# A change to a kernel

A Trainium2 kernel in raw Bass. Each change is traced through the code before it is run; then its result is given, and at the end why.

## The inputs

From the reference program:

~~~python
kernel_name = 'mk_cond_resid_d2_seqx_r2_5c0246'
~~~

The reference program's inputs, by name, type and shape:

~~~text
x: float32 [64, 128, 512]
cond_1024: float32 [64, 512]
L0_cond_W_f: float32 [512, 512]
L0_cond_b_f: float32 [512]
L0_cond_W_i: float32 [512, 512]
L0_cond_b_i: float32 [512]
L0_cond_W_h: float32 [512, 512]
L0_cond_b_h: float32 [512]
L1_cond_W_z: float32 [512, 512]
L1_cond_U_z: float32 [512, 512]
L1_cond_C_z: float32 [512, 512]
L1_cond_b_z: float32 [512]
L1_cond_W_r: float32 [512, 512]
L1_cond_U_r: float32 [512, 512]
L1_cond_C_r: float32 [512, 512]
L1_cond_b_r: float32 [512]
L1_cond_W: float32 [512, 512]
L1_cond_U: float32 [512, 512]
L1_cond_C: float32 [512, 512]
L1_cond_b: float32 [512]
~~~

## The kernel

This version passes the check below. Parts that the changes do not touch are left out, as marked.

~~~python
from contextlib import ExitStack
import concourse.bass as bass
from concourse import mybir
# ... lines 4 to 9 stand in the diff
AX = mybir.AxisListType
P = 128
KT = 4
B = 64
T = 128
NCH = 16
BC = B // NCH
TC = T // NCH
# ... lines 18 to 23 stand in the diff
JOINT = T - 2 * TC
LAST = (3, 6, 7)
PRODUCTS = ((0, 0), (1, 0), (0, 1))
def build(nc, x, cond, w1, b1, w2, u2, c2, b2, out):
    ctx = ExitStack()
    with ctx:
        def sb(name, n, dt=F32):
# ... lines 31 to 61 stand in the diff
        hn, Hst = two_each[0:2], two_each[2:4]
        xbuf = [raw01[:, 2048:4096], ST[:, 0:2048], raw01[:, 0:2048]]
        HL, RL = (sb(n, 2 * KT * B, F16)[:, :].rearrange("p (e s b) -> p e s b", e=KT, s=2) for n in ("HL", "RL"))
        hhi, hlo, rhi, rlo = HL[:, :, 0], HL[:, :, 1], RL[:, :, 0], RL[:, :, 1]
# ... lines 66 to 73 stand in the diff
            return d_x[c % 3], 16 * (c // 3 + (c % 3 > 0))
        def by_k(a):
            return a.rearrange("p (k n) -> p k n", k=KT)
# ... lines 77 to 92 stand in the diff
        s_ones, s_mask, s_lzero = sem("ones"), sem("mask"), sem("lzero")
# ... lines 94 to 111 stand in the diff
        s_rh, s_pr, s_zh, s_pz, s_ch, s_pc = (sem(n) for n in ("r_high", "prer_", "z_high", "prez_", "c_high", "preh_"))
        s_r, s_rhi, s_rf, s_rlo = (sem(n) for n in ("r", "rhi", "rf_", "rlo"))
        s_zc, s_z, s_zch, s_hh, s_t1 = (sem(n) for n in ("zc_", "z", "zch", "hh", "t1_"))
        s_hhi, s_H, s_hlo, s_hn, s_y = (sem(n) for n in ("hhi", "H", "hlo", "hn_", "y"))
        def pair_order(q):
            if q == 0:
                return ((0, 0), (0, 1), (1, 0), (1, 1), (2, 0), (2, 1))
# ... lines 119 to 128 stand in the diff
        def emptied(i):
# ... lines 130 to 135 stand in the diff
                e.wait_ge(*emptied(place[group] - 8))
        def slot(n):
            return slice((n % 2) * 512, (n % 2 + 1) * 512)
        def segments(n):
# ... lines 140 to 170 stand in the diff
        @block.sync
        def _(sp):
            def load_w1(i):
                g, half = W1_ORDER[i]
                sp.dma_start(half256(stage_k(g), half), half256(by_k(staged[g]), half)).then_inc(d_w1[i], 16)
            def load_stage(n):
                sp.dma_start(stage_at(n), staged[n]).then_inc(d_stage[n], 16)
            load_w1(0)
            for i, k in enumerate((0, 2)):
                sp.dma_start(xbuf[0][:, k * 512:(k + 2) * 512], x[0][:, k * 512:(k + 2) * 512]).then_inc(d_x0[i], 16)
            load_w1(1)
            sp.dma_start(B1, b1).then_inc(d_b1, 16)
            for i in range(2, 6):
                load_w1(i)
            sp.dma_start(CT, cond).then_inc(d_cond, 16)
# ... lines 186 to 194 stand in the diff
                    if c + 2 < NCH:
                        sp.wait_ge(s_px, 2 * c)
                        sp.dma_start(xbuf[(c + 2) % 3], x[c + 2]).then_inc(d_x[(c + 2) % 3], 16)
# ... lines 198 to 231 stand in the diff
                    sp.wait_ge(s_y, TC * (j + 1))
                    sp.dma_start(out[j], raw[j % 4]).then_inc(d_out[j % 4], 16)
                    if j + 4 < NCH:
                        sp.wait_ge(d_out[j % 4], 16 * (j // 4 + 1))
                        load_x1(j + 4)
                else:
                    for i, tt in enumerate(LAST):
                        a = LAST[i - 1] + 1 if i else 0
                        sp.wait_ge(s_y, TC * j + tt + 1)
                        sp.dma_start(out[j].rearrange("p (t n) -> p t n", t=TC)[:, a:tt + 1],
                                     YL[:, a:tt + 1].rearrange("p t e b -> p t (e b)")).then_inc(d_last[tt], 16)
            for j in range(NCH - 5, NCH - 1):
                sp.wait_ge(d_out[j % 4], 16 * (j // 4 + 1))
            for tt in LAST:
                sp.wait_ge(d_last[tt], 16)
        @block.scalar
        def _(act):
# ... lines 249 to 255 stand in the diff
                act.activation(XS[:, 0, 0, k:k + 2], by_k(xbuf[0])[:, k:k + 2], ACT.Copy).then_inc(s_x0hi, 1)
            for i in range(1, 6):
                w1_hi(i)
            def x_hi(c):
                act.wait_ge(*x_landed(c))
# ... lines 261 to 275 stand in the diff
                    e = n % KT
                    if n == 0:
                        act.wait_ge(d_b1, 16)
                    act.wait_ge(s_mm[0], n + 1)
# ... lines 280 to 315 left out
            for q in range(NQ):
# ... lines 317 to 324 left out
                if q < NQ - 1:
# ... lines 326 to 353 stand in the diff
                    act.wait_ge(s_pr, 2 * t + h + 1)
                    act.activation(two(rg, h), two(rg, h), ACT.Sigmoid).then_inc(s_r, 1)
                act.wait_ge(s_pz, t + 1)
                act.activation(zc, zg, ACT.Sigmoid, scale=-1.0).then_inc(s_zc, 1)
# ... lines 358 to 362 left out
                if t >= 2:
# ... lines 364 to 375 stand in the diff
            dve.memset(Hst[1], 0.0).then_inc(s_Hzero, 1)
# ... lines 377 to 383 stand in the diff
                dve.wait_ge(s_x0hi, i + 1)
                dve.tensor_tensor(XS[:, 0, 1, k:k + 2], by_k(xbuf[0])[:, k:k + 2], XF[:, 0, 0, k:k + 2],
                                  ALU.subtract).then_inc(s_x0lo, 1)
# ... lines 387 to 426 left out
            def finish(q):
# ... lines 428 to 435 left out
                if h == 0 and c >= 2:
                    dve.wait_ge(d_x1d[c % 2], 16 * (c // 2))
                dve.wait_ge(s_scanh, 2 * q + 2)
                dve.wait_ge(s_px, q + 1)
                o = x1c[c % 2].rearrange("p (j r t) -> p r j t", j=NCH, t=TC)[:, h * 8:(h + 1) * 8]
                g, v = (w.rearrange("p (r j t) -> p r j t", r=8, j=NCH) for w in (Gb[q % 2], Eb))
                dve.tensor_tensor(o, g, v, ALU.add).then_inc(s_x1, 1)
# ... lines 443 to 481 stand in the diff
                dve.wait_ge(s_cmm, C_ORDER.index(g) + 1)
                for e in range(KT):
# ... lines 484 to 544 stand in the diff
                w = 2 * B if joint else B
# ... lines 546 to 558 stand in the diff
                j, tt = divmod(t, TC)
# ... lines 560 to 598 left out
                dve.tensor_tensor(Hn, t1, zc, ALU.add).then_inc(s_H, 1)
                if t < T - 1:
                    dve.wait_ge(s_hhi, 2 * t + 2)
                    dve.wait_ge(s_H, t + 1)
                    dve.tensor_tensor(hlo, Hn, hhi, ALU.subtract).then_inc(s_hlo, 1)
# ... lines 604 to 609 stand in the diff
                              raw[(NCH - 1) % 4].rearrange("p (c e b t) -> p t e c b", c=NCH, e=KT, t=TC)[:, TC - 1],
                              hn[(T - 1) % 2].rearrange("p e (c b) -> p e c b", c=NCH), ALU.add).then_inc(s_y, 1)
        @block.tensor
        def _(pe):
# ... lines 614 to 617 left out
            def condition(g):
                b, n = bank("v", g), C_STAGE[g]
                s = stage_k(n)
                pe.wait_ge(d_cond, 16)
                pe.wait_ge(d_stage[n], 16)
                wait_bank(pe, "v", g)
                for e in range(KT):
                    for k in range(KT):
                        op = pe.matmul(ps[b][:, e * B:(e + 1) * B], s[:, k, e * P:(e + 1) * P], CT[:, k, :],
                                       start=k == 0, stop=k == KT - 1)
# ... lines 628 to 635 stand in the diff
                    wait_bank(pe, g, 2 * q + a)
                    for n in range(12):
                        (wp, xp), k = PRODUCTS[n // KT], n % KT
                        if c == 0 and a == 0:
                            if n == 0:
                                pe.wait_ge(s_w1hi, 3 * h + g + 1)
                            if n == KT:
                                pe.wait_ge(s_w1lo, 3 * h + g + 1)
# ... lines 644 to 647 left out
                        if c and h == 0 and i == 0 and n == 0:
# ... lines 649 to 683 stand in the diff
                for kk in (0, 1):
                    if s_hi is not None:
# ... lines 686 to 696 stand in the diff
                per = 2 * B if joint else B
                split = banks[0] != banks[1]
                for e in range(KT):
                    for k in range(KT):
# ... lines 701 to 707 stand in the diff
            for t in range(T):
                fill = fills_of_step(t)
                joint = t < JOINT
                if t == 0:
                    for b in range(5):
                        pe.wait_ge(*emptied(max(m for m in range(len(groups)) if m % 8 == b)))
# ... lines 714 to 735 left out
                for item in fill[LOOK:]:
                    project(*item)
        @block.gpsimd
        def _(pool):
            pool.memset(MK, 1.0).then_inc(s_ones, 1)
# ... lines 741 to 752 stand in the diff
                if t:
                    pool.wait_ge(s_H, t)
                else:
# ... lines 756 to 776 stand in the diff
# ... lines 777 to 779 left out
    tile = lambda w: np.ascontiguousarray(w.reshape(KT, P, 512).transpose(1, 0, 2).reshape(P, KT * 512))
    bias = lambda *b: np.ascontiguousarray(np.stack([v.reshape(KT, P) for v in b]).transpose(2, 0, 1))
# ... lines 782 to 803 left out
~~~

## The check

Each version is built for the chip and then run in the instruction-level simulator with its race detector on. The run must end, and the outputs must be finite and agree with the reference within bounds. A version can fail by a data race, a semaphore race, a deadlock, NaN or inf, wrong values, a read of memory that it has not written, or a refusal by the build. The simulator fills memory that was never written with NaN and refuses most reads of bytes that still belong to an earlier tile.

## Change 1, to the kernel above

~~~diff
--- before.py
+++ after.py
@@ -4,6 +4,7 @@
 F32 = mybir.dt.float32
 F32R = mybir.dt.float32r
 F16 = mybir.dt.float16
+BF16 = mybir.dt.bfloat16
 I32 = mybir.dt.int32
 ALU = mybir.AluOpType
 ACT = mybir.ActivationFunctionType
@@ -18,6 +19,9 @@
 NQ = 2 * NCH
 EPS = 1e-8
 HS = 2.0 ** 14
+EXPONENT = 0x7F800000
+FLOOR = 2.0 ** -90
+EARLY = NCH - 2
 LOOK = 4
 FILL = 18
 WARM = 14
@@ -31,31 +35,40 @@
             return ctx.enter_context(nc.sbuf_tensor(name, [P, n], dt))
         def sem(name):
             return ctx.enter_context(nc.semaphore(name))
+        w2d = nc.dram_tensor("w2_scratch", [3, P, 2 * KT * 512], F16, kind="Internal").ap()
         x1d = nc.dram_tensor("x1_scratch", [NCH, P, NCH, KT * TC * BC], F32, kind="Internal").ap()
-        W = sb("W", 2 * 3 * KT * 512, F32R)[:, :].rearrange("p (h g k n) -> p h g k n", h=2, g=3, k=KT)
+        w_at = -(-nc.sbuf_base // 32) * 32
+        W = sb("W", 3 * 2 * KT * 512, F32R)[:, :].rearrange("p (g h k n) -> p g h k n", g=3, h=2, k=KT)
+        WF = W.bitcast(F32)
+        xs_at = -(-nc.sbuf_base // 32) * 32
         XS = sb("XS", 2 * 2 * KT * 512, F32R)[:, :].rearrange("p (s h k n) -> p s h k n", s=2, h=2, k=KT)
-        XF, WF = XS.bitcast(F32), W.bitcast(F32)
-        U = sb("U", 2 * 3 * KT * 512, F16)[:, :].rearrange("p (h g k n) -> p h g k n", h=2, g=3, k=KT)
+        XF = XS.bitcast(F32)
+        U = sb("U", 3 * 2 * KT * 512, F16)[:, :].rearrange("p (g h k n) -> p g h k n", g=3, h=2, k=KT)
+        def over(name, offset, n, dt=F32):
+            return nc.alloc_sbuf_tensor_at(name, [P, n], dt, offset=offset)[:, :]
         raw01 = sb("raw01", 2 * 2048)
         AR = sb("AR", 16640)
-        raw = [raw01[:, 0:2048], raw01[:, 2048:4096], AR[:, 12288:14336], AR[:, 14336:16384]]
+        stage = [AR[:, 12288:14336], AR[:, 14336:16384]]
+        raw = [stage[0], raw01[:, 0:2048], raw01[:, 2048:4096], over("raw3", xs_at + 8192, 2048)]
         x1c = [AR[:, 0:2048], AR[:, 2048:4096]]
         Fb = [AR[:, 4096:5120], AR[:, 5120:6144]]
         Ib = [AR[:, 6144:7168], AR[:, 7168:8192]]
         Gb = [AR[:, 8192:9216], AR[:, 9216:10240]]
         Eb = AR[:, 10240:11264]
         MK = AR[:, 11264:11776]
-        stage = [AR[:, 12288:14336], AR[:, 14336:16384]]
-        XP = [AR[:, 6144 * i:6144 * (i + 1)].rearrange("p (g e n) -> p g e n", g=3, e=KT) for i in range(2)]
-        YL = AR[:, 0:2048].rearrange("p (t e b) -> p t e b", t=TC, e=KT)
+        W2 = over("W2", w_at, 12288, F16).rearrange("p (i h k n) -> p i h k n", i=3, h=2, k=KT)
+        XB = [a.rearrange("p (h k n) -> p h k n", h=2, k=KT) for a in (stage[1].bitcast(F16), over("XB1", xs_at, 4096, F16))]
+        XP = [a.rearrange("p (g e n) -> p g e n", g=3, e=KT) for a in (over("XP0", w_at + 24576, 6144), AR[:, 0:6144])]
+        YL = AR[:, 6144:8192].rearrange("p (t e b) -> p t e b", t=TC, e=KT)
+        junk = sb("junk", 1024, BF16)[:, :]
         Lb = sb("Lb", 8 * 129)[:, :]
         Ls = Lb.rearrange("p (s t) -> p s t", t=129)
         CT = sb("CT", KT * B)[:, :].rearrange("p (k b) -> p k b", k=KT)
         B1 = sb("B1", 12)[:, :].rearrange("p (g e) -> p g e", g=3)
         B2 = sb("B2", 12)[:, :].rearrange("p (g e) -> p g e", g=3)
         V = sb("V", 12 * B)[:, :].rearrange("p (g e b) -> p g e b", g=3, e=KT)
-        am, mx, ag = sb("am", 6), sb("mx", 4), sb("ag", 4)
-        ee, er, su, du = sb("ee", 4), sb("er", 4), sb("su", 4), sb("du", 4)
+        mx, ag, ee, er, up, dn = (sb(n, 8) for n in ("mx", "ag", "ee", "er", "up", "dn"))
+        xm, dx1 = sb("xm", NQ), sb("dx1", 6)
         ST = sb("ST", 10 * KT * B)
         (rg, zg, hg, rf, zc, t1, *two_each) = [ST[:, i * KT * B:(i + 1) * KT * B].rearrange("p (e b) -> p e b", e=KT)
                                                for i in range(10)]
@@ -66,8 +79,11 @@
         ps = [ctx.enter_context(nc.psum_tensor(f"ps{i}", [P, 512], F32)) for i in range(8)]
         W1F, W1I, W1H, UZ, UR, UH, CR, CZ, WR, WZ, CH, WH = range(12)
         staged = [*w1, *u2, c2[1], c2[0], w2[1], w2[0], c2[2], w2[2]]
+        STAGE = {W1F: 0, W1I: 1, WR: 0, WZ: 1, WH: 0, UZ: 1, UR: 0, UH: 1, CR: 0, CZ: 1, CH: 0}
+        SPLIT = (WR, WZ, WH, UZ, UR, UH)
+        X1A, X1B = 6, 7
         def stage_at(n):
-            return x1c[0] if n in (W1H, CH) else stage[0] if n == WH else stage[n % 2]
+            return x1c[0] if n == W1H else stage[STAGE[n]]
         def stage_k(n):
             return stage_at(n).rearrange("p (k n) -> p k n", k=KT)
         def x_landed(c):
@@ -77,16 +93,23 @@
         def half256(a, half):
             return a[:, :, half * 256:(half + 1) * 256]
         W1_ORDER = [(g, half) for half in range(2) for g in range(3)]
-        C_ORDER = (1, 0, 2)
-        C_STAGE = {1: CR, 0: CZ, 2: CH}
+        C_ORDER = (1, 2, 0)
+        C_STAGE = {1: CR, 2: CH, 0: CZ}
+        C_PAIR = {25: 1, 28: 2, 29: 0}
         W2_ORDER = (1, 0, 2)
-        W2_STAGE = {1: WR, 0: WZ, 2: WH}
+        def split_place(r):
+            return U[:, r] if r < 3 else U[:, SPLIT[r] - UZ]
+        def scale(i):
+            return slice(i, i + 1)
         d_w1 = [sem(f"d_w1_{i}") for i in range(6)]
         d_x0 = [sem("d_x0_0"), sem("d_x0_1")]
         d_x = [sem(f"d_x_{i}") for i in range(3)]
         d_b1, d_cond, d_b2 = sem("d_b1"), sem("d_cond"), sem("d_b2")
         d_stage = {n: sem(f"d_stage_{n}") for n in range(3, 12)}
+        d_w2s = [sem(f"d_w2s_{i}") for i in range(3)]
+        d_w2 = [sem(f"d_w2_{i}") for i in range(3)]
         d_x1d = [sem("d_x1d_0"), sem("d_x1d_1")]
+        d_x1e = sem("d_x1e")
         d_x1r = [sem(f"d_x1r_{i}") for i in range(4)]
         d_out = [sem(f"d_out_{i}") for i in range(4)]
         d_last = {tt: sem(f"d_last_{tt}") for tt in LAST}
@@ -94,18 +117,18 @@
         s_hzero, s_Hzero = sem("hl_zero"), sem("h_zero")
         s_w1hi, s_w1lo, s_x0hi, s_x0lo = sem("w1hi"), sem("w1lo"), sem("x0hi"), sem("x0lo")
         s_xhi, s_xlo = sem("xhi"), sem("xlo")
-        s_umax, s_mx, s_uall, s_uexp, s_ufloor, s_udown, s_urec, s_uup = (sem(n) for n in (
-            "u_max", "u_mx", "u_all", "u_exp", "u_floor", "u_down", "u_rec", "u_up"))
-        s_uhi, s_ulo = sem("uhi"), sem("ulo")
+        s_max, s_all, s_exp, s_inv, s_up, s_dn = (sem(n) for n in ("max", "all", "exp", "inv", "up", "dn"))
+        s_xm, s_dx1 = sem("x1_abs"), sem("dx1")
+        s_shi, s_slo = sem("split_hi"), sem("split_lo")
         s_mm = [sem(f"mm{g}") for g in range(3)]
         s_sig = [sem("sig_f"), sem("sig_i")]
         s_gs, s_fe, s_ni, s_lnf, s_lng = (sem(n) for n in ("gs", "fe", "ni", "ln_f", "ln_g"))
         s_scanl, s_arg, s_expl, s_exps = (sem(n) for n in ("scan_l", "arg", "exp_l", "exp_s"))
         s_s, s_scanh, s_h0, s_px, s_x1 = (sem(n) for n in ("s", "scan_h", "h0", "plus_x", "x1"))
         s_cmm, s_v = sem("c_mm"), sem("v")
-        s_w2hi, s_w2lo = sem("w2hi"), sem("w2lo")
         s_ehi, s_elo = sem("early_hi"), sem("early_lo")
-        s_lasthi, s_lastlo, s_copy = sem("last_hi"), sem("last_lo"), sem("x1copy")
+        s_lasthi, s_lastlo = sem("last_hi"), sem("last_lo")
+        s_pa, s_xpa, s_pb, s_xpb = sem("prj_a"), sem("xp_a"), sem("prj_b"), sem("xp_b")
         s_x1hi, s_x1lo = sem("x1hi"), sem("x1lo")
         s_prj, s_xp = sem("prj"), sem("xp")
         s_R, s_Z, s_C = sem("R"), sem("Z"), sem("C")
@@ -119,10 +142,10 @@
             return ((0, 0), (1, 0), (0, 1), (1, 1), (2, 0), (2, 1))
         groups = []
         for q in range(NQ):
-            if q == NQ - 1:
-                groups.append(("v", 1))
+            if q in C_PAIR:
+                groups.append(("v", C_PAIR[q]))
             groups += [(g, 2 * q + a) for g, a in pair_order(q)]
-        groups += [("v", 0), ("v", 2)]
+        groups += [("a", i) for i in range(12)] + [("b", i) for i in range(3)]
         place = {group: i for i, group in enumerate(groups)}
         def bank(*group):
             return place[group] % 8
@@ -130,6 +153,8 @@
             kind, n = groups[i]
             if kind == "v":
                 return s_v, C_ORDER.index(n) + 1
+            if kind in ("a", "b"):
+                return (s_xpa, n + 1) if kind == "a" else (s_xpb, KT * (n + 1))
             return (s_ni if kind == 2 else s_sig[kind]), n + 1
         def wait_bank(e, *group):
             if place[group] >= 8:
@@ -140,31 +165,30 @@
             return range(4 * (n % 2), 4 * (n % 2) + 4)
         R, C, Z, PB = (0, 1), (2, 3), 4, (5, 6, 7)
         def fills(j, part=None):
-            order = ((0, 0), (0, 1), (1, 0)) if j == 0 else PRODUCTS
-            return [(j, part, g, e, n % KT, *order[n // KT], n) for g in W2_ORDER for e in range(KT) for n in range(3 * KT)]
+            return [(j, part, g, e, n % KT, *PRODUCTS[n // KT], n) for g in W2_ORDER for e in range(KT) for n in range(3 * KT)]
         def fills_of_step(t):
             j, tt = divmod(t, TC)
             todo = fills(NCH - 1, 0) if j == NCH - 2 else fills(NCH - 1, 1) if j == NCH - 1 else fills(j + 1)
             per = 2 * FILL if j == NCH - 1 else FILL
             return todo[per * tt:per * (tt + 1)]
         def number(j, part, g, e):
-            return 12 * (j + (part or 0)) + KT * W2_ORDER.index(g) + e
+            return 12 * (j - 1 + (part or 0)) + KT * W2_ORDER.index(g) + e
         def xp_ready(t, g):
             j, tt = divmod(t, TC)
             return number(j, 2 * tt // TC if j == NCH - 1 else None, g, KT - 1) + 1
-        def columns(part):
-            steps = TC if part is None else TC // 2
-            return slice((part or 0) * steps * B, ((part or 0) + 1) * steps * B)
-        def x1_cols(a, j, e, tag):
-            v = a.rearrange("p (t c b) -> p t c b", t=TC, c=NCH)
-            return v[:, :, 0:NCH - 1] if tag == "early" else v
-        def raw_cols(j, e, tag):
-            v = raw[j % 4].rearrange("p (c e b t) -> p e t c b", c=NCH, e=KT, t=TC)[:, e]
-            return v[:, :, 0:NCH - 1] if tag == "early" else v
-        def last_cols(a):
-            return a.rearrange("p k (t c b) -> p k t c b", t=TC, c=NCH)[:, :, :, NCH - 1]
-        def last_src(j):
-            return x1c[1][:, j * 128:(j + 1) * 128].rearrange("p (e b t) -> p e t b", e=KT, t=TC)
+        def steps_of(part):
+            return slice(0, TC) if part is None else slice(part * TC // 2, (part + 1) * TC // 2)
+        CE = EARLY * BC
+        def by_step(a, n):
+            return a.rearrange("p (n t) -> p t n", n=n)
+        def raw_e(j, e):
+            return raw[j % 4].rearrange("p (c e n) -> p e c n", c=NCH, e=KT)[:, e]
+        def xb_e(j, h, e):
+            return XB[j % 2][:, h, e].rearrange("p (c n) -> p c n", c=NCH)
+        def late_src(c):
+            return x1c[c % 2][:, 0:128].rearrange("p (e n) -> p e n", e=KT)
+        def late_dst(h, c):
+            return XB[0][:, h, :, c * 32:(c + 1) * 32]
         def two(a, h):
             return a[:, 2 * h:2 * h + 2]
         block = ctx.enter_context(nc.Block())
@@ -186,9 +210,10 @@
             sp.dma_start(B2, b2).then_inc(d_b2, 16)
             for c in (1, 2):
                 sp.dma_start(xbuf[c], x[c]).then_inc(d_x[c], 16)
+            sp.wait_ge(s_w1lo, 4)
+            load_stage(SPLIT[0])
             sp.wait_ge(s_w1lo, 5)
-            load_stage(UZ)
-            load_stage(UR)
+            load_stage(SPLIT[1])
             for q in range(NQ):
                 c, h = divmod(q, 2)
                 if h == 0 and c >= 1:
@@ -198,34 +223,42 @@
                     sp.wait_ge(s_x1, 2 * c)
                     sp.dma_start(x1d[:, :, c - 1, :].rearrange("j p n -> p j n"),
                                  x1c[(c - 1) % 2].rearrange("p (j n) -> p j n", j=NCH)).then_inc(d_x1d[(c - 1) % 2], 16)
-                if q in (10, 17, 24):
-                    g = (10, 17, 24).index(q)
-                    sp.wait_ge(s_ulo, KT * (g + 1))
-                    load_stage(UH + g)
-                if q == NQ - 2:
-                    sp.wait_ge(d_x1d[(NCH - 3) % 2], 16 * ((NCH - 3) // 2 + 1))
-                    sp.wait_ge(d_x1d[(NCH - 2) % 2], 16 * ((NCH - 2) // 2 + 1))
-                    sp.wait_ge(s_px, 2 * (NCH - 1))
-                    sp.dma_start(raw[0][:, 0:(NCH - 1) * 128].rearrange("p (c n) -> p c n", n=128),
-                                 x1d[0, :, 0:NCH - 1]).then_inc(d_x1r[0], 16)
+                if q >= 6 and q % 4 == 2 and (q - 6) // 4 < 6:
+                    r = (q - 6) // 4
+                    sp.wait_ge(s_slo, 2 * (r + 1))
+                    if r < 3:
+                        sp.dma_start(w2d[r].rearrange("p (h k n) -> p h k n", h=2, k=KT), U[:, r]).then_inc(d_w2s[r], 16)
+                    load_stage((*SPLIT[2:], CR, CZ)[r])
+                if q == 26:
+                    sp.wait_ge(s_cmm, 1)
                     load_stage(CH)
-                    sp.wait_ge(s_cmm, 1)
-                    load_stage(WR)
-            sp.wait_ge(s_cmm, 2)
-            load_stage(WZ)
+                if q == 2 * EARLY + 1:
+                    sp.wait_ge(s_cmm, 2)
+                    for c in (EARLY - 2, EARLY - 1):
+                        sp.wait_ge(d_x1d[c % 2], 16 * (c // 2 + 1))
+                    sp.dma_start(raw[0][:, 0:EARLY * 128].rearrange("p (c n) -> p c n", n=128),
+                                 x1d[0, :, 0:EARLY]).then_inc(d_x1r[0], 16)
+            def load_w2(i):
+                sp.wait_ge(d_w2s[i], 16)
+                sp.dma_start(W2[:, i], w2d[i].rearrange("p (h k n) -> p h k n", h=2, k=KT)).then_inc(d_w2[i], 16)
+            sp.wait_ge(s_mm[0], 4 * NCH)
+            load_w2(0)
+            load_w2(1)
+            sp.wait_ge(s_mm[1], 4 * NCH)
+            load_w2(2)
             sp.wait_ge(s_x1, NQ)
             sp.dma_start(x1d[:, :, NCH - 1, :].rearrange("j p n -> p j n"),
                          x1c[(NCH - 1) % 2].rearrange("p (j n) -> p j n", j=NCH)).then_inc(d_x1d[(NCH - 1) % 2], 16)
-            sp.wait_ge(s_w2lo, 1)
-            load_stage(WH)
             sp.wait_ge(s_px, NQ)
-            sp.dma_start(raw[1][:, 0:(NCH - 1) * 128].rearrange("p (c n) -> p c n", n=128),
-                         x1d[1, :, 0:NCH - 1]).then_inc(d_x1r[1], 16)
+            sp.wait_ge(d_x1d[0], 16 * (NCH // 2))
+            sp.wait_ge(d_x1d[1], 16 * (NCH // 2))
             def load_x1(j):
                 sp.dma_start(raw[j % 4], x1d[j].rearrange("p c n -> p (c n)")).then_inc(d_x1r[j % 4], 16)
-            sp.wait_ge(s_w2lo, 3)
-            sp.wait_ge(d_x1d[1], 16 * (NCH // 2))
+            load_x1(1)
+            sp.dma_start(raw[0][:, EARLY * 128:].rearrange("p (c n) -> p c n", n=128),
+                         x1d[0, :, EARLY:]).then_inc(d_x1e, 16)
             load_x1(2)
+            sp.wait_ge(s_mm[2], 4 * (NCH - 1))
             load_x1(3)
             for j in range(NCH):
                 if j < NCH - 1:
@@ -249,7 +282,7 @@
             def w1_hi(i):
                 g, half = W1_ORDER[i]
                 act.wait_ge(d_w1[i], 16)
-                act.activation(half256(W[:, 0, g], half), half256(stage_k(g), half), ACT.Copy).then_inc(s_w1hi, 1)
+                act.activation(half256(W[:, g, 0], half), half256(stage_k(g), half), ACT.Copy).then_inc(s_w1hi, 1)
             w1_hi(0)
             for i, k in enumerate((0, 2)):
                 act.wait_ge(d_x0[i], 16)
@@ -261,15 +294,39 @@
                 if c >= 2:
                     act.wait_ge(s_mm[2], 4 * (c - 1))
                 act.activation(XS[:, c % 2, 0], by_k(xbuf[c % 3]), ACT.Copy).then_inc(s_xhi, 1)
-            def early_hi(j):
-                act.wait_ge(d_x1r[j], 16)
-                act.wait_ge(s_mm[2], 4 * (NCH - 1 + j))
+            def magnitudes(r):
+                act.wait_ge(d_stage[SPLIT[r]], 16)
+                act.activation(split_place(r)[:, 0], stage_k(SPLIT[r]), ACT.Abs, accum_out=mx[:, scale(r)]).then_inc(s_max, 1)
+            def x1_magnitudes(q):
+                c, h = divmod(q, 2)
+                act.wait_ge(s_x1, q + 1)
+                if q:
+                    act.wait_ge(s_xm, q)
+                a = x1c[c % 2].rearrange("p (j r) -> p j r", j=NCH)[:, :, h * 64:(h + 1) * 64]
+                act.activation(junk.rearrange("p (j r) -> p j r", j=NCH), a, ACT.Abs, accum_out=xm[:, q:q + 1]).then_inc(s_xm, 1)
+            def split_hi(r, half):
+                k = slice(2 * half, 2 * half + 2)
+                act.wait_ge(s_up, r + 1)
+                if r >= 3:
+                    act.wait_ge(d_w2s[SPLIT[r] - UZ], 16)
+                act.activation(split_place(r)[:, 0, k], stage_k(SPLIT[r])[:, k], ACT.Copy, scale=up[:, scale(r)]).then_inc(s_shi, 1)
+            def early_hi():
+                act.wait_ge(d_x1r[0], 16)
+                act.wait_ge(s_cmm, 3)
+                act.wait_ge(s_up, X1A + 1)
                 for e in range(KT):
-                    act.activation(x1_cols(XS[:, j % 2, 0, e], j, e, "early"), raw_cols(j, e, "early"),
-                                   ACT.Copy).then_inc(s_ehi, 1)
-            def w2_hi(g):
-                act.wait_ge(d_stage[W2_STAGE[g]], 16)
-                act.activation(W[:, 0, g], stage_k(W2_STAGE[g]), ACT.Copy).then_inc(s_w2hi, 1)
+                    act.activation(xb_e(0, 0, e)[:, 0:EARLY], raw_e(0, e)[:, 0:EARLY], ACT.Copy,
+                                   scale=up[:, scale(X1A)]).then_inc(s_ehi, 1)
+            def x1_hi(j, e):
+                if e == 0:
+                    act.wait_ge(d_x1r[j % 4], 16 * (j // 4 + 1))
+                    if j == 1:
+                        act.wait_ge(s_mm[2], 4 * (NCH - 1))
+                    elif j == 2:
+                        act.wait_ge(s_pb, 3)
+                    else:
+                        act.wait_ge(s_prj, 12 * (j - 2))
+                act.activation(xb_e(j, 0, e), raw_e(j, e), ACT.Copy, scale=up[:, scale(X1B)]).then_inc(s_x1hi, 1)
             def sigmoids(q):
                 F, I = Fb[q % 2], Ib[q % 2]
                 for n in (2 * q, 2 * q + 1):
@@ -326,28 +383,26 @@
                     act.preload_act_table_set("sigmoid_and_others")
                 if h == 0 and c + 1 < NCH:
                     x_hi(c + 1)
-                i = q - 2
-                if 0 <= i < 21 and i % 7 >= 3:
-                    g, k = i // 7, i % 7 - 3
-                    if k == 0:
-                        act.wait_ge(s_uup, g + 1)
-                    act.activation(U[:, 0, g, k], stage_at(UZ + g)[:, k * 512:(k + 1) * 512], ACT.Copy,
-                                   scale=su[:, g:g + 1]).then_inc(s_uhi, 1)
-            early_hi(0)
+                r, s = divmod(q - 2, 4)
+                if 0 <= r < 6:
+                    if s == 0 and r < 3:
+                        magnitudes(r)
+                    if s in (1, 2):
+                        split_hi(r, s - 1)
+                if q >= 2:
+                    x1_magnitudes(q - 2)
+                if q == NQ - 2:
+                    early_hi()
             exps(NQ - 1)
             start_state(NQ - 1)
+            x1_magnitudes(NQ - 2)
+            x1_magnitudes(NQ - 1)
             act.preload_act_table_set("sigmoid_and_others")
-            def last_hi(j):
-                act.wait_ge(s_mm[2], 4 * (NCH - 1 + j))
-                act.activation(last_cols(XS[:, j % 2, 0]), last_src(j), ACT.Copy).then_inc(s_lasthi, 1)
-            act.wait_ge(s_mm[1], 4 * NCH)
-            w2_hi(1)
-            act.wait_ge(s_x1, NQ)
-            last_hi(0)
-            last_hi(1)
-            w2_hi(0)
-            w2_hi(2)
-            early_hi(1)
+            act.wait_ge(s_up, X1B + 1)
+            for c in (EARLY, EARLY + 1):
+                act.activation(late_dst(0, c), late_src(c), ACT.Copy, scale=up[:, scale(X1B)]).then_inc(s_lasthi, 1)
+            for e in range(KT):
+                x1_hi(1, e)
             for t in range(T):
                 j, tt = divmod(t, TC)
                 for h in range(2):
@@ -364,12 +419,7 @@
                     act.wait_ge(s_y, t - 1)
                 act.activation(hn[t % 2], Hst[t % 2], ACT.Copy, scale=1.0 / HS).then_inc(s_hn, 1)
                 if 2 <= tt < 6 and j + 2 < NCH:
-                    e = tt - 2
-                    if e == 0:
-                        act.wait_ge(d_x1r[(j + 2) % 4], 16 * ((j + 2) // 4 + 1))
-                        act.wait_ge(s_prj, 12 * (j + 1))
-                    act.activation(x1_cols(XS[:, j % 2, 0, e], j, e, ""), raw_cols(j + 2, e, ""),
-                                   ACT.Copy).then_inc(s_x1hi, 1)
+                    x1_hi(j + 2, tt - 2)
         @block.vector
         def _(dve):
             dve.memset(HL, 0.0).then_inc(s_hzero, 1)
@@ -377,7 +427,7 @@
             def w1_lo(i):
                 g, half = W1_ORDER[i]
                 dve.wait_ge(s_w1hi, i + 1)
-                dve.tensor_tensor(half256(W[:, 1, g], half), half256(stage_k(g), half), half256(WF[:, 0, g], half),
+                dve.tensor_tensor(half256(W[:, g, 1], half), half256(stage_k(g), half), half256(WF[:, g, 0], half),
                                   ALU.subtract).then_inc(s_w1lo, 1)
             w1_lo(0)
             for i, k in enumerate((0, 2)):
@@ -443,39 +493,40 @@
             def x_lo(c):
                 dve.wait_ge(s_xhi, c)
                 dve.tensor_tensor(XS[:, c % 2, 1], by_k(xbuf[c % 3]), XF[:, c % 2, 0], ALU.subtract).then_inc(s_xlo, 1)
-            def u_step(i):
-                g, s = divmod(i, 7)
-                n, c = UZ + g, slice(g, g + 1)
-                if s < 2:
-                    if s == 0:
-                        dve.wait_ge(d_stage[n], 16)
-                    dve.tensor_reduce(am[:, 2 * g + s:2 * g + s + 1], stage_at(n)[:, s * 1024:(s + 1) * 1024], AX.X, ALU.max,
-                                      apply_absolute_value=True).then_inc(s_umax, 1)
-                elif s == 2:
-                    dve.wait_ge(s_umax, 2 * g + 2)
-                    dve.tensor_tensor(mx[:, c], am[:, 2 * g:2 * g + 1], am[:, 2 * g + 1:2 * g + 2], ALU.max).then_inc(s_mx, 1)
-                    dve.wait_ge(s_uall, g + 1)
-                    dve.tensor_scalar(ee[:, c].bitcast(I32), ag[:, c].bitcast(I32), 0x7F800000, None,
-                                      ALU.bitwise_and).then_inc(s_uexp, 1)
-                    dve.wait_ge(s_uexp, g + 1)
-                    dve.tensor_scalar(er[:, c], ee[:, c], 2.0 ** -90, None, ALU.max).then_inc(s_ufloor, 1)
-                    dve.wait_ge(s_ufloor, g + 1)
-                    dve.tensor_scalar(du[:, c], er[:, c], 2.0 ** -28, None, ALU.mult).then_inc(s_udown, 1)
-                    dve.reciprocal(ee[:, c], er[:, c]).then_inc(s_urec, 1)
-                    dve.wait_ge(s_urec, g + 1)
-                    dve.tensor_scalar(su[:, c], ee[:, c], 2.0 ** 14, None, ALU.mult).then_inc(s_uup, 1)
-                else:
-                    k = s - 3
-                    if k == 0:
-                        dve.wait_ge(s_uup, g + 1)
-                    dve.wait_ge(s_uhi, KT * g + k + 1)
-                    dve.scalar_tensor_tensor(out=U[:, 1, g, k], in0=stage_at(n)[:, k * 512:(k + 1) * 512], scalar=su[:, c],
-                                             in1=U[:, 0, g, k], op0=ALU.mult, op1=ALU.subtract).then_inc(s_ulo, 1)
-            def early_lo(j):
+            def exponent(i):
+                c = scale(i)
+                dve.wait_ge(s_all, i + 1)
+                dve.tensor_scalar(ee[:, c].bitcast(I32), ag[:, c].bitcast(I32), EXPONENT, None, ALU.bitwise_and).then_inc(s_exp, 1)
+                dve.tensor_scalar(er[:, c].bitcast(I32), ag[:, c].bitcast(I32), EXPONENT, EXPONENT,
+                                  ALU.bitwise_and, ALU.bitwise_xor).then_inc(s_inv, 1)
+                dve.wait_ge(s_exp, i + 1)
+                f = 2.0 ** -14 / (HS if 3 <= i < 6 else 1)
+                dve.tensor_scalar(dn[:, c], ee[:, c], FLOOR, f, ALU.max, ALU.mult).then_inc(s_dn, 1)
+                dve.wait_ge(s_inv, i + 1)
+                dve.tensor_scalar(up[:, c], er[:, c], 2.0 / FLOOR, 2.0 ** 13, ALU.min, ALU.mult).then_inc(s_up, 1)
+            def u_largest(r):
+                dve.wait_ge(d_stage[SPLIT[r]], 16)
+                dve.tensor_reduce(mx[:, scale(r)], stage_at(SPLIT[r]), AX.X, ALU.max, apply_absolute_value=True).then_inc(s_max, 1)
+            def x1_largest(i, n):
+                dve.wait_ge(s_xm, n)
+                dve.tensor_reduce(mx[:, scale(i)], xm[:, 0:n], AX.X, ALU.max).then_inc(s_max, 1)
+            def x1_down(i):
+                dve.wait_ge(s_dn, i + 1)
+                dve.tensor_scalar(dx1[:, 3 * (i - X1A):3 * (i - X1A) + 3], dn[:, 0:3], dn[:, scale(i)], None, ALU.mult).then_inc(s_dx1, 1)
+            def split_lo(r, half):
+                k = slice(2 * half, 2 * half + 2)
+                dve.wait_ge(s_shi, 2 * r + half + 1)
+                dve.scalar_tensor_tensor(out=split_place(r)[:, 1, k], in0=stage_k(SPLIT[r])[:, k], scalar=up[:, scale(r)],
+                                         in1=split_place(r)[:, 0, k], op0=ALU.mult, op1=ALU.subtract).then_inc(s_slo, 1)
+            def early_lo():
                 for e in range(KT):
-                    dve.wait_ge(s_ehi, KT * j + e + 1)
-                    dve.tensor_tensor(x1_cols(XS[:, j % 2, 1, e], j, e, "early"), raw_cols(j, e, "early"),
-                                      x1_cols(XF[:, j % 2, 0, e], j, e, "early"), ALU.subtract).then_inc(s_elo, 1)
+                    dve.wait_ge(s_ehi, e + 1)
+                    dve.scalar_tensor_tensor(out=xb_e(0, 1, e)[:, 0:EARLY], in0=raw_e(0, e)[:, 0:EARLY], scalar=up[:, scale(X1A)],
+                                             in1=xb_e(0, 0, e)[:, 0:EARLY], op0=ALU.mult, op1=ALU.subtract).then_inc(s_elo, 1)
+            def x1_lo(j, e):
+                dve.wait_ge(s_x1hi, KT * (j - 1) + e + 1)
+                dve.scalar_tensor_tensor(out=xb_e(j, 1, e), in0=raw_e(j, e), scalar=up[:, scale(X1B)],
+                                         in1=xb_e(j, 0, e), op0=ALU.mult, op1=ALU.subtract).then_inc(s_x1lo, 1)
             def add_b2(g):
                 if g == C_ORDER[0]:
                     dve.wait_ge(d_b2, 16)
@@ -484,61 +535,87 @@
                     op = dve.tensor_scalar(V[:, g, e], ps[bank("v", g)][:, e * B:(e + 1) * B], B2[:, g, e:e + 1], None, ALU.add)
                     if e == KT - 1:
                         op.then_inc(s_v, 1)
-            def w2_lo(g):
-                dve.wait_ge(s_w2hi, W2_ORDER.index(g) + 1)
-                dve.tensor_tensor(W[:, 1, g], stage_k(W2_STAGE[g]), WF[:, 0, g], ALU.subtract).then_inc(s_w2lo, 1)
-            def last_lo(j):
-                dve.wait_ge(s_lasthi, j + 1)
-                dve.tensor_tensor(last_cols(XS[:, j % 2, 1]), last_src(j), last_cols(XF[:, j % 2, 0]),
-                                  ALU.subtract).then_inc(s_lastlo, 1)
             for q in range(NQ):
                 c, h = divmod(q, 2)
-                if q == NQ - 1:
-                    add_b2(1)
                 if h == 1 and c + 1 < NCH:
                     x_lo(c + 1)
+                if q in C_PAIR:
+                    add_b2(C_PAIR[q])
+                r, s = divmod(q - 2, 4)
+                if s == 1 and 0 <= r < 6:
+                    exponent(r)
+                if q == NQ - 2:
+                    x1_largest(X1A, 2 * EARLY)
                 gates(q)
                 candidate(2 * q)
-                if 0 <= q - 2 < 21 and (q - 2) % 7 < 3:
-                    u_step(q - 2)
-                if 0 <= q - 3 < 21 and (q - 3) % 7 >= 3:
-                    u_step(q - 3)
+                if s == 0 and 3 <= r < 6:
+                    u_largest(r)
+                if s in (2, 3) and 0 <= r < 6:
+                    split_lo(r, s - 2)
                 if q:
                     hidden(q - 1)
+                if q == NQ - 2:
+                    exponent(X1A)
+                    x1_down(X1A)
+                if q == NQ - 1:
+                    early_lo()
                 scan_logs(q)
                 candidate(2 * q + 1)
                 if q:
                     finish(q - 1)
-            early_lo(0)
             hidden(NQ - 1)
             finish(NQ - 1)
-            last_lo(0)
-            dve.wait_ge(s_mm[2], 4 * NCH)
-            w2_lo(1)
-            last_lo(1)
-            add_b2(0)
-            add_b2(2)
-            w2_lo(0)
+            def evacuate_a(n):
+                g, e = W2_ORDER[n // KT], n % KT
+                dve.wait_ge(s_pa, n + 1)
+                dve.wait_ge(s_v, 3)
+                if n == 0:
+                    dve.wait_ge(s_dx1, 1)
+                dve.scalar_tensor_tensor(out=XP[0][:, g, e].rearrange("p (t n) -> p t n", t=TC)[:, :, 0:CE],
+                                         in0=by_step(ps[bank("a", n)][:, 0:CE * TC], CE), scalar=dx1[:, n // KT:n // KT + 1],
+                                         in1=V[:, g, e, 0:CE].unsqueeze(1).to_broadcast([P, TC, CE]),
+                                         op0=ALU.mult, op1=ALU.add).then_inc(s_xpa, 1)
+            def evacuate_b(n):
+                g, e = W2_ORDER[n // KT], n % KT
+                dve.wait_ge(s_pb, n + 1)
+                if n == 0:
+                    dve.wait_ge(s_dx1, 2)
+                dve.scalar_tensor_tensor(out=XP[0][:, g, e].rearrange("p (t n) -> p t n", t=TC)[:, :, CE:],
+                                         in0=by_step(ps[bank("b", n // KT)][:, e * 64:(e + 1) * 64], B - CE),
+                                         scalar=dx1[:, 3 + n // KT:4 + n // KT],
+                                         in1=V[:, g, e, CE:].unsqueeze(1).to_broadcast([P, TC, B - CE]),
+                                         op0=ALU.mult, op1=ALU.add).then_inc(s_xpb, 1)
+            for n in range(4):
+                evacuate_a(n)
+            x1_largest(X1B, NQ)
+            for n in (4, 5):
+                evacuate_a(n)
+            exponent(X1B)
+            x1_down(X1B)
+            for i, c in enumerate((EARLY, EARLY + 1)):
+                dve.wait_ge(s_lasthi, i + 1)
+                dve.scalar_tensor_tensor(out=late_dst(1, c), in0=late_src(c), scalar=up[:, scale(X1B)],
+                                         in1=late_dst(0, c), op0=ALU.mult, op1=ALU.subtract).then_inc(s_lastlo, 1)
+            for n in range(6, 12):
+                evacuate_a(n)
+            for n in range(12):
+                evacuate_b(n)
+            for e in range(KT):
+                x1_lo(1, e)
             def evacuate(j, part, g, e):
                 i = number(j, part, g, e)
-                cols = columns(part)
-                n = (cols.stop - cols.start) // B
-                if j == 0:
-                    if i == 0:
-                        dve.wait_ge(s_copy, 2)
-                        dve.wait_ge(s_lastlo, 2)
-                        dve.wait_ge(d_x1d[1], 16 * (NCH // 2))
-                    dve.wait_ge(s_v, C_ORDER.index(g) + 1)
+                tt = steps_of(part)
+                n = tt.stop - tt.start
+                if i == 0:
+                    dve.wait_ge(d_x1d[0], 16 * (NCH // 2))
+                    dve.wait_ge(d_x1d[1], 16 * (NCH // 2))
+                    dve.wait_ge(s_lasthi, 2)
                 dve.wait_ge(s_prj, i + 1)
-                dve.tensor_tensor(XP[j % 2][:, g, e, cols].rearrange("p (t b) -> p t b", b=B),
-                                  ps[PB[i % 3]][:, 0:n * B].rearrange("p (t b) -> p t b", b=B),
-                                  V[:, g, e].unsqueeze(1).to_broadcast([P, n, B]), ALU.add).then_inc(s_xp, 1)
-            for g in W2_ORDER:
-                if g == 0:
-                    w2_lo(2)
-                for e in range(KT):
-                    evacuate(0, None, g, e)
-            early_lo(1)
+                gi = W2_ORDER.index(g)
+                dve.scalar_tensor_tensor(out=XP[j % 2][:, g, e].rearrange("p (t n) -> p t n", t=TC)[:, tt],
+                                         in0=by_step(ps[PB[i % 3]][:, 0:n * B], B), scalar=dx1[:, 3 + gi:4 + gi],
+                                         in1=V[:, g, e].unsqueeze(1).to_broadcast([P, n, B]),
+                                         op0=ALU.mult, op1=ALU.add).then_inc(s_xp, 1)
             def add_x(t, dst, b, g, es, s_high, s_done, count):
                 j, tt = divmod(t, TC)
                 joint = t < JOINT
@@ -546,13 +623,17 @@
                 src = ps[b][:, 0:len(es) * w].rearrange("p (e b) -> p e b", e=len(es))
                 xx = XP[j % 2][:, g, es[0]:es[-1] + 1, tt * B:(tt + 1) * B]
                 o = dst[:, es[0]:es[-1] + 1]
-                dve.wait_ge(s_xp, xp_ready(t, g))
-                op = dve.scalar_tensor_tensor(out=o, in0=src[:, :, 0:B], scalar=du[:, g:g + 1], in1=xx,
+                if j == 0:
+                    dve.wait_ge(s_xpa, KT * (W2_ORDER.index(g) + 1))
+                    dve.wait_ge(s_xpb, KT * (W2_ORDER.index(g) + 1))
+                else:
+                    dve.wait_ge(s_xp, xp_ready(t, g))
+                op = dve.scalar_tensor_tensor(out=o, in0=src[:, :, 0:B], scalar=dn[:, scale(3 + g)], in1=xx,
                                               op0=ALU.mult, op1=ALU.add)
                 if joint:
                     op.then_inc(s_high, 1)
                     dve.wait_ge(s_high, count)
-                    op = dve.scalar_tensor_tensor(out=o, in0=src[:, :, B:], scalar=du[:, g:g + 1], in1=o,
+                    op = dve.scalar_tensor_tensor(out=o, in0=src[:, :, B:], scalar=dn[:, scale(3 + g)], in1=o,
                                                   op0=ALU.mult, op1=ALU.add)
                 op.then_inc(s_done, 1)
             for t in range(T):
@@ -604,6 +685,8 @@
                 for jj, part, g, e, k, wp, xp, n in fill[LOOK:]:
                     if n == 11:
                         evacuate(jj, part, g, e)
+                if 3 <= tt < 7 and j + 2 < NCH:
+                    x1_lo(j + 2, tt - 3)
             dve.wait_ge(s_hn, T)
             dve.wait_ge(s_y, T - 1)
             dve.tensor_tensor(YL[:, TC - 1].rearrange("p e (c b) -> p e c b", c=NCH),
@@ -628,8 +711,8 @@
                 op.then_inc(s_cmm, 1)
             for q in range(NQ):
                 c, h = divmod(q, 2)
-                if q == NQ - 1:
-                    condition(1)
+                if q in C_PAIR:
+                    condition(C_PAIR[q])
                 for i, (g, a) in enumerate(pair_order(q)):
                     e = 2 * h + a
                     b = bank(g, 2 * q + a)
@@ -649,35 +732,54 @@
                             pe.wait_ge(s_xhi, c)
                         if c and h == 0 and i == 0 and n == 2 * KT:
                             pe.wait_ge(s_xlo, c)
-                        op = pe.matmul(ps[b][:, :], W[:, wp, g, k, e * P:(e + 1) * P], XS[:, c % 2, xp, k, :],
+                        op = pe.matmul(ps[b][:, :], W[:, g, wp, k, e * P:(e + 1) * P], XS[:, c % 2, xp, k, :],
                                        start=n == 0, stop=n == 11)
                     op.then_inc(s_mm[g], 1)
-            condition(0)
-            condition(2)
+            def second_weights(gi, wp, k, e):
+                return W2[:, gi, wp, k, e * P:(e + 1) * P]
+            for i in range(12):
+                e = i % KT
+                wait_bank(pe, "a", i)
+                for n in range(12):
+                    (wp, xp), k = PRODUCTS[n // KT], n % KT
+                    if e == 0 and n == 0:
+                        pe.wait_ge(d_w2[i // KT], 16)
+                    if i == 0 and n < KT:
+                        pe.wait_ge(s_ehi, n + 1)
+                    if i == 0 and n >= 2 * KT:
+                        pe.wait_ge(s_elo, k + 1)
+                    op = pe.matmul(ps[bank("a", i)][:, 0:CE * TC], second_weights(i // KT, wp, k, e), XB[0][:, xp, k, 0:CE * TC],
+                                   start=n == 0, stop=n == 11)
+                op.then_inc(s_pa, 1)
+            for i in range(12):
+                e = i % KT
+                if e == 0:
+                    wait_bank(pe, "b", i // KT)
+                for n in range(12):
+                    (wp, xp), k = PRODUCTS[n // KT], n % KT
+                    if i == 0 and n == 0:
+                        pe.wait_ge(s_lasthi, 2)
+                    if i == 0 and n == 2 * KT:
+                        pe.wait_ge(s_lastlo, 2)
+                    op = pe.matmul(ps[bank("b", i // KT)][:, e * 64:(e + 1) * 64], second_weights(i // KT, wp, k, e),
+                                   XB[0][:, xp, k, CE * TC:], start=n == 0, stop=n == 11)
+                op.then_inc(s_pb, 1)
             def project(j, part, g, e, k, wp, xp, n):
                 i = number(j, part, g, e)
-                cols = columns(part)
                 if n == 0:
                     if i < 3:
                         pe.wait_ge(*emptied(max(m for m in range(len(groups)) if m % 8 == PB[i])))
                     else:
                         pe.wait_ge(s_xp, i - 2)
-                    if g == W2_ORDER[0] and e == 0 and part is None or part == 0 and g == W2_ORDER[0] and e == 0:
-                        if j < 2:
-                            pe.wait_ge(s_elo, KT * (j + 1))
-                            pe.wait_ge(s_lastlo, j + 1)
-                        else:
-                            pe.wait_ge(s_x1lo, KT * (j - 1))
-                    if j == 0 and e == 0:
-                        pe.wait_ge(s_w2hi, W2_ORDER.index(g) + 1)
-                if j == 0 and e == 0 and n == 2 * KT:
-                    pe.wait_ge(s_w2lo, W2_ORDER.index(g) + 1)
-                op = pe.matmul(ps[PB[i % 3]][:, 0:cols.stop - cols.start], W[:, wp, g, k, e * P:(e + 1) * P],
-                               XS[:, j % 2, xp, k, cols], start=n == 0, stop=n == 11)
+                    if g == W2_ORDER[0] and e == 0 and not part:
+                        pe.wait_ge(s_x1lo, KT * j)
+                x = XB[j % 2][:, xp, k]
+                if part is not None:
+                    x = x.rearrange("p (n t) -> p n t", t=TC)[:, :, steps_of(part)]
+                m = 512 if part is None else 256
+                op = pe.matmul(ps[PB[i % 3]][:, 0:m], second_weights(W2_ORDER.index(g), wp, k, e), x, start=n == 0, stop=n == 11)
                 if n == 11:
                     op.then_inc(s_prj, 1)
-            for item in fills(0):
-                project(*item)
             def recurrent_first(t, banks, g, S, s_hi):
                 joint = t < JOINT
                 per = 2 * B if joint else B
@@ -686,11 +788,11 @@
                         pe.wait_ge(s_hi, 2 * t + kk + (1 if S is RL else -1))
                     for e in range(KT):
                         for k in (2 * kk, 2 * kk + 1):
-                            for up in ((1,) if joint else (0, 1)):
+                            for uh in ((1,) if joint else (0, 1)):
                                 b = banks[e // 2]
                                 col = (e if banks[0] == banks[1] else e % 2) * per
-                                opens = kk == 0 and k == 0 and up == int(joint) and (e % 2 == 0 if banks[0] != banks[1] else e == 0)
-                                pe.matmul(ps[b][:, col:col + B], U[:, up, g, k, e * P:(e + 1) * P], S[:, k, 0],
+                                opens = kk == 0 and k == 0 and uh == int(joint) and (e % 2 == 0 if banks[0] != banks[1] else e == 0)
+                                pe.matmul(ps[b][:, col:col + B], U[:, g, uh, k, e * P:(e + 1) * P], S[:, k, 0],
                                           start=opens, stop=False, skip_group_check=True)
             def recurrent_second(t, banks, g, S, s_done):
                 joint = t < JOINT
@@ -701,7 +803,7 @@
                         b = banks[e // 2]
                         col = (e % 2 if split else e) * per
                         closes = k == KT - 1 and (e % 2 == 1 if split else e == KT - 1)
-                        op = pe.matmul(ps[b][:, col:col + per], U[:, 0, g, k, e * P:(e + 1) * P],
+                        op = pe.matmul(ps[b][:, col:col + per], U[:, g, 0, k, e * P:(e + 1) * P],
                                        S[:, k] if joint else S[:, k, 1], start=False, stop=closes, skip_group_check=True)
                         if closes:
                             op.then_inc(s_done, 1)
@@ -741,12 +843,9 @@
             pool.wait_ge(s_ones, 1)
             pool.memset(MK.rearrange("p (s t) -> p s t", t=T)[:, :, 0:1], 0.0).then_inc(s_mask, 1)
             pool.memset(Lb, 0.0).then_inc(s_lzero, 1)
-            for g in range(3):
-                pool.wait_ge(s_mx, g + 1)
-                pool.partition_all_reduce(ag[:, g:g + 1], mx[:, g:g + 1], P, bass.bass_isa.ReduceOp.max).then_inc(s_uall, 1)
-            pool.wait_ge(s_x1, NQ)
-            for j in (1, 0):
-                pool.tensor_copy(raw[j][:, (NCH - 1) * 128:], x1c[1][:, j * 128:(j + 1) * 128]).then_inc(s_copy, 1)
+            for i in range(8):
+                pool.wait_ge(s_max, i + 1)
+                pool.partition_all_reduce(ag[:, scale(i)], mx[:, scale(i)], P, bass.bass_isa.ReduceOp.max).then_inc(s_all, 1)
             for t in range(T):
                 j, tt = divmod(t, TC)
                 pool.wait_ge(s_zc, t + 1)
@@ -756,21 +855,15 @@
                     pool.wait_ge(s_Hzero, 1)
                 pool.tensor_tensor(zc, zc, Hst[(t + 1) % 2], ALU.mult).then_inc(s_zch, 1)
                 if t < T - 1:
-                    if j < 2 and tt == 0:
-                        pool.wait_ge(d_x1r[j], 16)
-                        pool.wait_ge(s_elo, KT * (j + 1))
-                        pool.wait_ge(s_copy, 2)
-                    if j >= 2 and tt == 0:
-                        pool.wait_ge(s_x1lo, KT * (j - 1))
+                    if j == 0 and tt == 0:
+                        pool.wait_ge(s_elo, KT)
+                        pool.wait_ge(d_x1e, 16)
+                    if j >= 1 and tt == 0:
+                        pool.wait_ge(s_x1lo, KT * j)
                     pool.wait_ge(s_hn, t + 1)
                     v = raw[j % 4].rearrange("p (c e b t) -> p t e c b", c=NCH, e=KT, t=TC)[:, tt]
                     y = v if j < NCH - 1 else YL[:, tt].rearrange("p e (c b) -> p e c b", c=NCH)
                     pool.tensor_tensor(y, v, hn[t % 2].rearrange("p e (c b) -> p e c b", c=NCH), ALU.add).then_inc(s_y, 1)
-                if 2 <= tt < 6 and j + 2 < NCH:
-                    e = tt - 2
-                    pool.wait_ge(s_x1hi, KT * j + e + 1)
-                    pool.tensor_tensor(x1_cols(XS[:, j % 2, 1, e], j, e, ""), raw_cols(j + 2, e, ""),
-                                       x1_cols(XF[:, j % 2, 0, e], j, e, ""), ALU.subtract).then_inc(s_x1lo, 1)
 def kernel(**inputs):
     import numpy as np
     import concourse.bacc as bacc
~~~

### Trace

1. The diff, in order.
   - Constants `EXPONENT`, `FLOOR` and `EARLY` (14) are added.
   - `W`, `U` are relaid by gate. `W2`, `XP0` lie over `W`; `XB1`, `raw3` lie over `XS`; `raw[0]` and `XB[0]` are the two stages. `w2d` is new DRAM scratch.
   - `STAGE`, `SPLIT`, `C_PAIR` and new semaphores are added. `groups` gains 12 "a" and 3 "b" banks, with matching `emptied` entries.
   - SP: new stage loads, `w2d` store and reload, early and late x1 loads.
   - ACT: Abs with `accum_out`, scaled fp16 high parts, `early_hi`, `x1_hi`.
   - DVE: `exponent`, low parts, `evacuate_a`, `evacuate_b`, rescaled `evacuate`.
   - PE: conditions at pairs 25, 28, 29; the "a" and "b" projections; `project` on `W2` and `XB`.
   - Pool: eight all-reduces, the copies removed, new waits.

2. Do the overlays fit and free in time? `W` is 3*2*4*512*4 = 49152 bytes, 16384 per gate. `W2` is 24576 bytes: parts 0 and 1 cover gate 0, part 2 the high half of gate 1. `XP0` takes 24576..49151. `load_w2(0)`, `load_w2(1)` follow `s_mm[0] >= 64`, and 2 increments in each of 32 pairs give exactly 64. `load_w2(2)` follows `s_mm[1] >= 64`. `XP0` is first written after `s_pa`, which PE raises after all its gate matmuls; the Trainium skill's TensorE page says MATMULs start and complete in program order. Closed.

3. `XS[:, 0]` spans 16384 bytes: `XB1` has the first 8192, `raw3` the next. Chunk 14 is its last user. `load_x1(3)` and `x1_hi(1)` wait `s_mm[2] >= 60`, which is all of chunks 0..14. Those waits order both overlays.

4. Stages. `s_w1lo >= 4` covers both halves of gate 0, then WR enters stage 0; `>= 5` does the same for WZ in stage 1. At q=6, `s_slo >= 2` releases stage 0 to WH; q=10 gives UZ to stage 1; q=14 UR to stage 0; q=18 UH to stage 1; q=22 CR to stage 0; q=26 CZ to stage 1. CH waits `s_cmm >= 1`, so CR is used. Raw 0 at q=29 waits `s_cmm >= 2`, so CH is used. `early_hi` waits `s_cmm >= 3` before writing stage 1. No reuse is early.

5. Splits, r=0: magnitudes at q=2, exponent at q=3, high halves at q=3 and 4, low at q=4 and 5. Last, r=5: `u_largest` at q=22, exponent 23, high 23 and 24, low 24 and 25. `s_max` changes producer at r=3, but DVE has waited `s_all >= 3` in `exponent(2)` by then, so the increments are ordered. For r=3..5 ACT waits `d_w2s` before overwriting `U`.

6. Scale values. The Abs accumulator is a sum, not a maximum. A sum bounds the maximum, so fp16 cannot overflow. With ee = 2^E, the inverted exponent is 2/2^E, `up` = 2^14/2^E and `dn` = 2^E*2^-14: product 1. For U the extra 1/HS restores the former 2^-28. `dx1` indices follow (R, Z, H), as `W2_ORDER` does. A sum about 1000 times the maximum still leaves high parts near 2^4 and low parts near 2^-7. Values hold.

7. Could pair 30 deadlock? DVE's `x1_largest(X1A, 28)` needs `s_xm` 28, raised by ACT at q=29, which needs `s_x1` 28 from DVE at q=28. ACT's `early_hi` ends its q=30 and needs `s_up` 7, which DVE gives in its q=30 after `hidden(29)`. Parts of those bodies are left out, but no printed wait closes a cycle. Does ACT's magnitude read of `x1c` race `finish` two chunks later? The order rests on the `exps` of a later pair feeding `hidden`; those bodies are not printed, and the printed sequence fits.

8. "a" banks. `groups` has 32*6 + 3 = 195 entries before them, so "a" has places 195..206 and "b" 207..209, in banks 7, 0, 1. Each "a" has its own bank and one `s_pa`, raised by its last matmul; `evacuate_a(n)` waits n+1. For an "a" group PE reuses a bank only through `wait_bank`. For ("b", 0), place 207-8=199 is ("a", 4), so `s_xpa >= 5`. Sound.

9. "b" banks hold four e blocks each: `ps[bank("b", i // KT)][:, e * 64:(e + 1) * 64]`. PE runs i = 0..11 and each i ends with `op.then_inc(s_pb, 1)`. Only `e == 0` waits for a bank. DVE's `evacuate_b(n)` does `dve.wait_ge(s_pb, n + 1)` and reads `ps[bank("b", n // KT)]`. What keeps them apart inside a bank?
   - n=0: DVE passes at `s_pb >= 1` and reads bank 7, columns 0..63. PE goes straight on to i=1, writing bank 7, columns 64..127. Nothing in i=1 waits on `s_xpb`.
   - n=5: DVE reads bank 0, columns 64..127 at `s_pb >= 6`, with PE free to be on i=6 in bank 0, columns 128..191.
   - n=11: last block of bank 1, PE finished with it; clean, as are n=3 and n=7.

   The columns are disjoint, but the Trainium skill's PSUM page says a different address in the same bank and quadrant still collides for a TensorE write with a VectorE read, and that guarding must be by bank. All 128 partitions, so all quadrants, are shared.

10. Could timing or an indirect chain close it? DVE reaches `evacuate_b(0)` after `evacuate_a(11)`, which waits `s_pa >= 12`; that precedes the whole "b" loop in PE order and bounds nothing inside it. The `s_lasthi` and `s_lastlo` waits occur only at i=0. Bank 7 needs 48 matmuls and DVE is let in after 12, so overlap is likely as well as unordered. Elsewhere the banks are kept whole: `add_b2` waits for `s_cmm`, raised after all four e blocks.

11. Remaining places. `x1_hi(2)` waits `s_pb >= 3` although "b" raises it to 12, but it is issued in step 2, after step 0 results from PE, which follow the "b" loop in order. `XP[1]` over `x1c` waits `d_x1d` 128 twice and `s_lasthi` 2. Pool's add into raw 0 waits `s_elo` 4 and `d_x1e`. `project` waits `s_x1lo` 4*j. No further fault.

12. Weighing: overlays, stages, scales and counts close. What stays open is the "b" evacuation, where DVE reads a bank whose later column blocks PE is still free to write. It is unordered on every run and met before the recurrence starts. The forecast is a PSUM bank conflict between PE and DVE; the remaining doubt is whether the detector marks disjoint columns of one bank.

Verdict before the run: it fails with a data race (chance of passing: 12 in 100).

### Result

The version failed with a data race.

~~~text
PsumBankConflict: PSUM bank conflict (core 0): DVE READ(ps7) and the earlier PE WRITE(ps7) both use PSUM bank 7, partitions 0-31, and nothing orders them: the earlier instruction is PE instruction #2549 and engine DVE is only synchronized with PE instructions through #2522.
Prior Instruction I-14159 :  PE Matmult out=[dt.float32@ps7_set+192:[[512, 128], [1, 64]]] in=[dt.float16@AR_set+30144:[[33280, 128], [1, 64]], dt.float16@W2_50_set+1408:[[12288, 128], [1, 128]]] start_tensor_calc=False stop_tensor_calc=False tile_size=(128, 128) tile_position=(0, 0) 
Current Instruction I-4794 : DVE TensorScalarPtr wait:S[dx1]>=2 out=[dt.float32@XP0_52_set+2104:[[6144, 128], [64, 8], [1, 8]]] in=[dt.float32@ps7_set:[[512, 128], [1, 8], [8, 8]], dt.float32@dx1_set+3:[[6, 128], [1, 1]], dt.float32@V_set+312:[[768, 128], [0, 8], [1, 8]]] op0=AluOpType.mult reverse0=False op1=AluOpType.add reverse1=False apply_transpose=False is_tensor_scalar_addr=False is_scalar_tensor_tensor=True is_tensor_tensor_scan=False negate_second_output=False  update:S[xp_b]++1
~~~

## Trying a fix

Step 9: `evacuate_b(0)` reads ps7 at columns 0..63 after PE #2522; PE #2549 writes the `e` = 3 block, +192. `s_pb` should count banks, raised at `e == KT - 1` and awaited as `n // KT + 1`. The `s_pb` wait for 3 in `x1_hi` then means all three banks.

~~~diff
--- before.py
+++ after.py
@@ -578,5 +578,5 @@
             def evacuate_b(n):
                 g, e = W2_ORDER[n // KT], n % KT
-                dve.wait_ge(s_pb, n + 1)
+                dve.wait_ge(s_pb, n // KT + 1)
                 if n == 0:
                     dve.wait_ge(s_dx1, 2)
@@ -764,5 +764,6 @@
                     op = pe.matmul(ps[bank("b", i // KT)][:, e * 64:(e + 1) * 64], second_weights(i // KT, wp, k, e),
                                    XB[0][:, xp, k, CE * TC:], start=n == 0, stop=n == 11)
-                op.then_inc(s_pb, 1)
+                if e == KT - 1:
+                    op.then_inc(s_pb, 1)
             def project(j, part, g, e, k, wp, xp, n):
                 i = number(j, part, g, e)
~~~

PE raises `s_pb` once per bank, three times in all, after the last matmul into that bank, so each DVE read of the bank follows all its writes. No PE wait in the "b" loop needs `s_xpb`, so no cycle arises, and the largest awaited count is 3. `emptied` counts `s_xpb` and is unchanged. The remaining risk is a second fault in the recurrence, such as an overlay race or a value out of bounds, that this stop hid. Chance of passing: 85 in 100.

The patched version passed the check.

The run confirms that raising `s_pb` once per bank and waiting for `n // KT + 1` removes the conflict and that no further fault shows; the patched version was not run on a chip. The patch cures the fault. It gives up only the overlap of reading a bank's early blocks while PE writes its later ones. The two hunks belong together, and neither was tested alone. The pass needed no other line changed.

## Why change 1 failed

The deciding rule is per bank and quadrant, not per address: the PSUM page of the Trainium skill says that another address there still collides. Before the change each group of 12 projection matmuls wrote a bank that held no other group until DVE had read it, and `add_b2` read its four blocks after one `s_cmm` increment per bank. A chip would be exposed too: that page reports `PSUM_COLLISION` and wrong data for colliding readers, though this kernel was not run there.

The trace in hindsight. The forecast of the trace was right. Step 9 decided it and named the very read in the message, n=0 on bank 7; step 10 rightly found no indirect wait inside the "b" loop. The write that the message names is two blocks later than step 9's example, i=3 instead of i=1.

Step 8 has one false phrase: "Each "a" has its own bank". Twelve groups at places 195 to 206 use eight banks, so a8 to a11 reuse those of a0 to a3, guarded by `wait_bank`.

Step 7 rests partly on bodies left out (`exps`, `hidden`).

The first result settles step 12's doubt: disjoint columns of one bank are flagged. The patched version passed with only the "b" count changed, so nothing else in the change failed the check.

To carry over. When several accumulation groups are packed into one PSUM bank as column blocks, check that each read is ordered against every matmul into the same bank and quadrants, those into other blocks included. Either the reader waits for the last of them, as here, or PE waits for the read before it writes the next block.
